# A change to a kernel

A Trainium2 kernel in Tile. Each change is traced through the code before it is run; then its result is given, and at the end why.

## The inputs

The reference program's inputs, by name, type and shape:

~~~text
x: float32 [32, 96, 56, 56]
L0_conv_w1: float32 [576, 96, 1, 1]
L0_conv_g1: float32 [576]
L0_conv_b1: float32 [576]
L0_conv_m1: float32 [576]
L0_conv_v1: float32 [576]
L0_conv_w2: float32 [576, 1, 3, 3]
L0_conv_g2: float32 [576]
L0_conv_b2: float32 [576]
L0_conv_m2: float32 [576]
L0_conv_v2: float32 [576]
L0_conv_se_w1: float32 [24, 576, 1, 1]
L0_conv_se_b1: float32 [24]
L0_conv_se_w2: float32 [576, 24, 1, 1]
L0_conv_se_b2: float32 [576]
L0_conv_w3: float32 [96, 576, 1, 1]
L0_conv_g3: float32 [96]
L0_conv_b3: float32 [96]
L0_conv_m3: float32 [96]
L0_conv_v3: float32 [96]
L1_conv_ln_g: float32 [2, 96]
L1_conv_ln_b: float32 [2, 96]
L1_conv_in_w: float32 [2, 96, 384]
L1_conv_conv_w: float32 [2, 192, 4]
L1_conv_conv_b: float32 [2, 192]
L1_conv_xproj_w: float32 [2, 192, 38]
L1_conv_dt_w: float32 [2, 6, 192]
L1_conv_dt_b: float32 [2, 192]
L1_conv_A_log: float32 [2, 192, 16]
L1_conv_Dp: float32 [2, 192]
L1_conv_out_w: float32 [2, 192, 96]
L1_conv_gp_w: float32 [96, 96]
L1_conv_gp_b: float32 [96]
L1_conv_fus_w: float32 [96, 192]
L1_conv_fus_b: float32 [96]
L1_conv_bn_g: float32 [96]
L1_conv_bn_b: float32 [96]
~~~

## The kernel

This version passes the check below. Parts that the changes do not touch are left out, as marked.

~~~python
import math
from contextlib import ExitStack
import numpy as np
import concourse.bass as bass
import concourse.tile as tile
from concourse import bass_isa, mybir
from concourse._compat import with_exitstack
from concourse.masks import make_identity
F32 = mybir.dt.float32
AF = mybir.ActivationFunctionType
ALU = mybir.AluOpType
AX = mybir.AxisListType
PSUM = bass.MemoryType.PSUM
DRAM = bass.MemoryType.DRAM
EPS = 1e-5
B, C, H, W = 32, 96, 56, 56
L = H * W
HID, RED = 576, 24
NCT = 5
CTP = [128, 128, 128, 128, 64]
NL, NS, DIN, RANK, KC = 2, 16, 192, 6, 4
LC = 784
HB = LC // 2
LP = 512
NQ = L // LC
RB = HB // W
DG = 8
DB, SN = 32, 4
SG = NS // SN
NB = DIN // 64
NT = 2 * NB * SG
TK = 112
NK = LC // TK
ROUND = 12582912.0
PE_TILES = (0, 1)
FOLD = NCT - 1
SEEN = [(ct, r) for ct in PE_TILES for r in range(4)] + [(ct, 0) for ct in range(NCT) if ct not in PE_TILES]
NSEE = len(SEEN)
G1, B1, M1, V1, G2, B2, M2, V2, SEB2, TAP = 0, 1, 2, 3, 4, 5, 6, 7, 8, 9
NHP = TAP + 9
G3, B3, M3, V3, GPB, FUSB, BNG, BNB, LNG, LNB = 0, 1, 2, 3, 4, 5, 6, 7, 8, 10
NCP = 12
@with_exitstack
def conv_mamba_kernel(ctx, tc, a, out):
    nc = tc.nc
    v, s, g, pe, sp = nc.vector, nc.scalar, nc.gpsimd, nc.tensor, nc.sync
    const = ctx.enter_context(tc.tile_pool(name="const", bufs=1))
    dram = ctx.enter_context(tc.tile_pool(name="dram", bufs=1, space=DRAM))
    def halves(ap):
        return ap.rearrange("p (a l) -> p a l", a=2)
    x1d = [out[b] for b in range(B)]
    pred = [dram.tile([C, L], F32, name=f"pred{b}", tag=f"pred{b}") for b in range(B)]
    def load(name, shape):
        t = const.tile(list(shape), F32, name=name, tag=name)
        sp.dma_start(t, a[name])
        return t
    cp = load("cp", [C, NCP])
    epsc = const.tile([128, 1], F32, name="epsc", tag="epsc")
# ... lines 59 to 61 left out
    g2 = const.tile([C, B], F32, name="g2", tag="g2")
    stats = const.tile([C, 2, B * NQ * 2], F32, name="stats", tag="stats")
    pivot = const.tile([C, 1], F32, name="pivot", tag="pivot")
    def bn_fold(pool, gam, bet, mean, var, p, n, name):
        inv = pool.tile([p, n], F32, name=f"inv{name}", tag=f"inv{name}")
        sh = pool.tile([p, n], F32, name=f"sh{name}", tag=f"sh{name}")
        s.activation(inv, var, AF.Sqrt, bias=epsc[:p])
        v.reciprocal(inv, inv)
        v.tensor_mul(inv, inv, gam)
        v.tensor_mul(sh, mean, inv)
        v.tensor_sub(sh, bet, sh)
        return inv, sh
    with ExitStack() as ph:
        wts = ph.enter_context(tc.tile_pool(name="l0w", bufs=1))
        small = ph.enter_context(tc.tile_pool(name="l0s", bufs=2))
        xin = ph.enter_context(tc.tile_pool(name="l0x", bufs=3))
        hp3 = ph.enter_context(tc.tile_pool(name="l0hp", bufs=1))
        hid = ph.enter_context(tc.tile_pool(name="l0h", bufs=13))
        xo = ph.enter_context(tc.tile_pool(name="l0o", bufs=2))
        dps = ph.enter_context(tc.tile_pool(name="l0d", bufs=4, space=PSUM))
        mm = ph.enter_context(tc.tile_pool(name="mm", bufs=2, space=PSUM))
        def banks(name):
            return mm.tile([128, 2, 512], F32, name=name, tag="mm")
        def loadw(name, shape):
            t = wts.tile(list(shape), F32, name=name, tag=name)
            sp.dma_start(t, a[name])
            return t
        def wtile(name, shape):
            return wts.tile(list(shape), F32, name=name, tag=name)
        NPER = 3 + C + RED
# ... lines 92 to 99 left out
        def fake_quant(w, p, shape, name):
            mx = small.tile([p, 1], F32, name=f"mx{name}", tag=f"mx{name}", bufs=1)
            sc = small.tile([p, 1], F32, name=f"sc{name}", tag=f"sc{name}", bufs=1)
            rs = small.tile([p, 1], F32, name=f"rs{name}", tag=f"rs{name}", bufs=1)
            q = small.tile([p, *shape], F32, name=f"q{name}", tag=f"q{name}", bufs=1)
# ... lines 105 to 114 left out
        xs, maps, h2s, pools, se = {}, {}, {}, {}, {}
        def load_x(b):
            if b < B:
                xs[b] = xin.tile([C, L], F32, name=f"x{b}", tag="x")
                sp.dma_start(xs[b], a["x"][b])
# ... lines 120 to 129 left out
        turn = wtile("turn", [128, NSEE, NPER])
# ... lines 131 to 141 left out
        def folded(name, t):
            to = wtile(name, [128, t.shape[-1]])
            for h in range(2):
                sp.dma_start(to[h * 64 : h * 64 + 64], t[:64])
            return to
# ... lines 147 to 158 left out
        diag = wtile("diag", [128, len(PE_TILES), 9, 32])
# ... lines 160 to 162 left out
        NHB = 3
        hpad = []
        for i in range(NHB):
            t = hp3.tile([128, H + 2, W + 2], F32, name=f"hpad{i}", tag=f"hpad{i}")
            v.memset(t, 0.0)
            hpad.append(t)
        hfold = hp3.tile([128, H // 2 + 2, W + 2], F32, name="hfold", tag="hfold")
# ... lines 170 to 210 left out
        def h2(b, ct, half):
            t = h2s[b, ct, half] = hid.tile([128, 4, HB], F32, name=f"h2_{b}_{ct}_{half}", tag="h2")
            return t
        def pooled(b, ct, r, half):
            if b not in pools:
                pools[b] = small.tile([128, 2, NSEE], F32, name=f"pool{b}", tag="pool", bufs=3)
            return pools[b][:, half, SEEN.index((ct, r)) : SEEN.index((ct, r)) + 1]
        def taps_pe(b, ct, half):
# ... lines 219 to 221 left out
            ps = [dps.tile([128, 512], F32, name=f"dw_{b}_{ct}_{half}_{r}", tag="dw") for r in range(4)]
# ... lines 223 to 233 left out
            for r in range(4):
# ... lines 235 to 237 left out
                )
        def taps_dve(b, ct, half, ts):
            if not 0 <= b < B:
                return
# ... lines 242 to 245 left out
            for t in ts:
# ... lines 247 to 252 left out
                else:
                    v.scalar_tensor_tensor(acc, src, tap, acc, ALU.mult, ALU.add)
        def taps_fold(b, ts):
            if not 0 <= b < B:
                return
# ... lines 258 to 267 left out
        def silu_dve(b, ct, half):
            if not 0 <= b < B:
                return
            e = SEEN.index((ct, 0))
            t = h2s[b, ct, half]
            s.activation(t, t, AF.Silu, bias=tsh[:, e], scale=tinv[:, e], accum_out=pooled(b, ct, 0, half))
        def squeeze(b):
            if not 0 <= b < B:
                return
            d = se[b] = {}
            hsum = d["hsum"] = small.tile([128, NSEE], F32, name=f"hsum{b}", tag="hsum")
            pool = pools.pop(b)
            v.tensor_add(hsum[:, : NSEE - 1], pool[:, 0, : NSEE - 1], pool[:, 1, : NSEE - 1])
            v.tensor_copy(hsum[:, NSEE - 1 :], pool[:, 0, NSEE - 1 :])
        def excite1(b):
            if not 0 <= b < B:
                return
            d = se[b]
            p1 = banks(f"se1_{b}")
            for e in range(NSEE):
                pe.matmul(p1[:RED, 0, 0:1], tsew1[:, e, :], d["hsum"][:, e : e + 1], start=e == 0, stop=e == NSEE - 1)
            s1 = d["s1"] = small.tile([RED, 1], F32, name=f"s1_{b}", tag="s1")
            s.activation(s1, p1[:RED, 0, 0:1], AF.Silu, bias=seb1, scale=1.0 / L)
        def excite2(b):
            if not 0 <= b < B:
                return
            d = se[b]
            p2 = banks(f"se2_{b}")
            for e in range(NSEE):
                pe.matmul(p2[:, 0, e : e + 1], tsew2[:, e, :], d["s1"], start=True, stop=True)
            gate = d["gate"] = small.tile([128, NSEE], F32, name=f"gate{b}", tag="gate")
            v.tensor_add(gate, tseb.rearrange("p e o -> p (e o)"), p2[:, 0, :NSEE])
            s.activation(gate, gate, AF.Sigmoid)
        def gated_w3(b):
            if not 0 <= b < B:
                return
            w3s = se[b]["w3s"] = small.tile([128, NSEE, C], F32, name=f"w3s{b}", tag="w3s", bufs=1)
            v.tensor_mul(w3s, tw3, se[b]["gate"].unsqueeze(2).to_broadcast([128, NSEE, C]))
            se[b]["xsum"] = small.tile([C, NQ], F32, name=f"xsum{b}", tag="xsum")
        def project(b, half):
            if not 0 <= b < B:
                return
            w3s = se[b]["w3s"]
            for q in (2 * half, 2 * half + 1):
                ps = banks(f"c3_{b}_{q}")
                for k in range(2):
                    r = 2 * (q - 2 * half) + k
                    for ct in range(NCT):
                        e = SEEN.index((ct, r if ct in PE_TILES else 0))
                        p = slice(half * 64, half * 64 + 64) if ct == FOLD else slice(0, 128)
                        h = h2s[b, ct, 0 if ct == FOLD else half]
                        pe.matmul(ps[:C, k, :HB], w3s[p, e, :], h[p, r, :], start=ct == 0, stop=ct == NCT - 1)
                x1 = se[b]["x1", q] = xo.tile([C, LC], F32, name=f"x1_{b}_{q}", tag="x1")
                s.activation(halves(x1), ps[:C, :, :HB], AF.Identity, bias=sh3, scale=inv3)
                g.tensor_add(x1, x1, xs[b][:, q * LC : (q + 1) * LC])
                sp.dma_start(x1d[b][:, q * LC : (q + 1) * LC], x1)
        def sum_x(b, half):
            if not 0 <= b < B:
                return
            for q in (2 * half, 2 * half + 1):
                v.tensor_reduce(se[b]["xsum"][:, q : q + 1], se[b].pop(("x1", q)), AX.X, ALU.add)
            if half == 1:
                xm = se[b]["xm"] = small.tile([C, 1], F32, name=f"xmean{b}", tag="xmean")
                v.tensor_reduce(xm, se[b]["xsum"], AX.X, ALU.add)
        def global_branch(b):
# ... lines 333 to 337 left out
            gp = small.tile([C, 1], F32, name=f"gp{b}", tag="gp")
# ... lines 339 to 381 left out
    with ExitStack() as ph:
        wts = ph.enter_context(tc.tile_pool(name="l1w", bufs=1))
        dpool = ph.enter_context(tc.tile_pool(name="l1da", bufs=2, space=PSUM))
        cpool = ph.enter_context(tc.tile_pool(name="l1c", bufs=1, space=PSUM))
        ypool = ph.enter_context(tc.tile_pool(name="l1y", bufs=1, space=PSUM))
        pp = ph.enter_context(tc.tile_pool(name="l1p", bufs=2, space=PSUM))
        udram = ph.enter_context(tc.tile_pool(name="l1u", bufs=3, space=DRAM))
        init = ExitStack()
        once = init.enter_context(tc.tile_pool(name="l1i", bufs=1))
        def loadw(name, shape, pool=wts, by=sp):
            t = pool.tile(list(shape), F32, name=name, tag=name)
            by.dma_start(t, a[name])
            return t
        def bank(name):
            return pp.tile([128, 512], F32, name=name, tag="p")
        def wt(shape, tag, bufs, n):
            return work.tile(shape, F32, name=f"{tag}_{n}", tag=tag, bufs=bufs)
        cen = loadw("cen", [C, C])
        mean1 = loadw("mean1", [C, 1])
        inw = loadw("inw", [C, NL, 2 * DIN], once)
        oww = loadw("outw", [C, NL, 2, C], once)
        dpc = loadw("dp", [C, NL, 2, KC + 3], once)
        eye = wts.tile([128, 128], F32, name="eye", tag="eye")
        make_identity(nc, eye)
        rel = wts.tile([128, DB], F32, name="rel", tag="rel")
        v.tensor_reduce(rel, eye.rearrange("p (m s) -> p m s", s=SN), AX.X, ALU.add)
        def pieces():
            for k, c, o, hc, c0 in ((0, 64, 0, 0, 0), (1, DB, 0, 0, 64), (1, DB, DB, 1, 0), (2, 64, 0, 1, DB)):
                for h in range(2):
                    yield slice(h * 64 + o, h * 64 + o + c), k, h, slice(c0, c0 + c), hc
        outw = wts.tile([128, NL, NB, C], F32, name="outw", tag="outwb")
        dp = wts.tile([128, NL, NB, 2], F32, name="dp", tag="dpb")
        for to, k, h, src, hc in pieces():
            sp.dma_start(outw[to, :, k, :], a["outw"][src, :, hc, :])
            s.dma_start(dp[to, :, k, :], a["dp"][src, :, hc, KC + 1 : KC + 3])
        araw = loadw("acol", [128, NL, NT], once, s)
        move = once.tile([128, SG, DG, SN], F32, name="move", tag="move")
        v.tensor_copy(move, eye.rearrange("p (j s d) -> p j d s", j=SG, s=SN))
        acol = wts.tile([128, SG, NL, 2 * NB], F32, name="acol", tag="acolb")
        ps = bank("acol")
        for j in range(SG):
            for m in range(DB // DG):
                pe.matmul(
                    ps[m * 32 : m * 32 + 32, j * NL * 2 * NB : (j + 1) * NL * 2 * NB], move[:, j].rearrange("p d s -> p (d s)"),
                    araw[:, :, m :: DB // DG], start=True, stop=True,
                )
        s.activation(acol, ps[:, : SG * NL * 2 * NB].rearrange("p (j i t) -> p j i t", j=SG, i=NL), AF.Exp)
        v.tensor_scalar(acol, acol, -1.0, None, ALU.mult)
        wz = wts.tile([C + 1, NL, DIN], F32, name="wz", tag="wz")
        wx = wts.tile([C + 1, NL, KC, DIN], F32, name="wx", tag="wx")
        lnb = once.tile([C, NL, C + 1], F32, name="lnb", tag="lnb")
        v.memset(lnb, 0.0)
        inx = once.tile([C + 1, NL, DIN], F32, name="inx", tag="inx")
# ... lines 435 to 455 left out
        wbc = wts.tile([128, NL, NB, 64], F32, name="wbc", tag="wbc")
        g.memset(wbc, 0.0)
        wd = wts.tile([128, NL, NB, 64], F32, name="wd", tag="wd")
        g.memset(wd, 0.0)
        dd = wts.tile([128, NL, NB, 64], F32, name="dd", tag="dd")
        for to, k, h, src, hc in pieces():
# ... lines 462 to 467 left out
        outt = once.tile([C, DIN], F32, name="outt", tag="outt")
# ... lines 469 to 477 left out
        for k in range(NB):
            ps = bank(f"wf_{k}")
            for h in range(2):
                r = slice(h * 64, h * 64 + 64)
                pe.matmul(ps[r, :C], outt[:, k * 64 : k * 64 + 64], fusw[:, 0, :], start=True, stop=True)
            v.tensor_copy(outw[:, NL - 1, k, :], ps[:, :C])
        state = [wts.tile([128, NT], F32, name=f"state{i}", tag=f"state{i}") for i in range(NL)]
        xn = wts.tile([C + 1, KC - 1 + LC], F32, name="xn", tag="xn")
        g.memset(xn[C : C + 1, :], 1.0)
        tails = [wts.tile([C + 1, KC - 1], F32, name=f"tail{i}", tag=f"tail{i}") for i in range(NL)]
        init.close()
        work = ph.enter_context(tc.tile_pool(name="l1", bufs=1))
        MAIN = "natural_log_exp_and_others"
        nch = B * NQ
        TURNS = (range(NK - NK // 2), range(NK - NK // 2, NK))
        units = [(0, 0), (1, 0)]
        for c in range(2, nch):
            units += [(c, 0), (c - 2, 1)]
        units += [(nch - 2, 1), (nch - 1, 1)]
        data = [{} for _ in units]
        seqs = {}
        def through(t, func):
            s.activation(t, t, func)
            s.preload_act_table_set(MAIN)
        both = [slice(h * 64, h * 64 + 64) for h in range(2)]
        def cols(h):
            return slice(h * HB, h * HB + HB)
        def prepare(n):
            c, i = units[n]
            b, q = divmod(c, NQ)
            d = data[n]
            def load():
                if i == 0:
                    seqs[c, 0] = wt([C, LC], "seq0", 3, n)
                    sp.dma_start(seqs[c, 0], x1d[b][:, q * LC : (q + 1) * LC])
            def center(h):
                ps = d["cen", h] = bank(f"cen_{n}_{h}")
                pe.matmul(ps[:C, :HB], cen, seqs[c, i][:, cols(h)], start=True, stop=True)
            def square(h):
                if h == 0:
                    d["sq"] = wt([C, LC], "sq", 1, n)
                s.activation(d["sq"][:, cols(h)], d["cen", h][:C, :HB], AF.Square)
            def variance():
                ps = d["var"] = bank(f"var_{n}")
                for k in range(NK):
                    pe.matmul(ps[:TK, k : k + 1], d["sq"][:, k * TK : (k + 1) * TK], mean1, start=True, stop=True)
            def root():
                va = d["va"] = wt([TK, NK], "va", 1, n)
                rs = d["rs"] = d["var"][:TK, 16 : 16 + NK]
                s.activation(va, d["var"][:TK, :NK], AF.Identity, bias=epsc[:TK])
                s.activation(rs, va, AF.Ln)
                s.activation(rs, rs, AF.Exp, scale=-0.5)
                if q > 0:
                    s.copy(xn[:, : KC - 1], tails[i])
            def newton(step):
                va, rs = d["va"], d["rs"]
                if step == 0:
                    d["nw"] = wt([TK, NK], "nw", 1, n)
                    v.scalar_tensor_tensor(d["nw"], rs, -0.5, va, ALU.mult, ALU.mult)
                if step == 1:
                    v.tensor_mul(d["nw"], d["nw"], rs)
                if step == 2:
                    to = wt([TK, NK], "rs", 1, n)
                    v.scalar_tensor_tensor(to, d["nw"], 1.5, rs, ALU.add, ALU.mult)
                    d["rs"] = to
                    if q == 0:
                        g.memset(xn[:, : KC - 1], 0.0)
            def turn(m):
                ps = d["ct", m] = bank(f"ct_{n}_{m}")
                for k in TURNS[m]:
                    o = (k - TURNS[m][0]) * C
                    pe.matmul(ps[:TK, o : o + C], seqs[c, i][:, k * TK : (k + 1) * TK], cen, start=True, stop=True)
            def normalise(m):
                if m == 0:
                    d["xt"] = wt([TK, NK, C], "xt", 1, n)
                for k in TURNS[m]:
                    o = (k - TURNS[m][0]) * C
                    s.activation(d["xt"][:, k, :], d["ct", m][:TK, o : o + C], AF.Copy, scale=d["rs"][:, k : k + 1])
            def turn_back(h):
                ps = d["xn", h] = bank(f"xn_{n}_{h}")
                for k in range(NK):
                    lo, hi = max(k * TK, h * HB), min((k + 1) * TK, h * HB + HB)
                    if lo < hi:
                        pe.matmul(
                            ps[:C, lo - h * HB : hi - h * HB], d["xt"][:, k, :],
                            eye[:TK, lo - k * TK : hi - k * TK], start=True, stop=True,
                        )
            def normal(h):
                to = xn[:C, KC - 1 + h * HB : KC - 1 + h * HB + HB]
                s.copy(to, d["xn", h][:C, :HB])
            def trail():
                if q + 1 < NQ:
                    s.copy(tails[i], xn[:, LC:])
            def conv(k, taps):
                if taps[0] == 0:
                    d["xs", k] = bank(f"xs_{n}_{k}")
                for o in taps:
                    for h in range(2):
                        pe.matmul(
                            d["xs", k][h * 64 : h * 64 + 64, :HB], wx[:, i, o, k * 64 : k * 64 + 64],
                            xn[:, o + h * HB : o + h * HB + HB], start=o == 0, stop=o == KC - 1,
                        )
            def keep(tag, bufs, ps, k):
                if k == 0:
                    d[tag] = wt([128, NB, HB], tag, bufs, n)
                if tag == "dl":
                    s.activation(d[tag][:, k, :], d[ps, k][:, :HB], AF.Identity, bias=dp[:, i, k, 0:1])
                else:
                    s.copy(d[tag][:, k, :], d[ps, k][:, :HB])
            def gate(k):
                ps = d["zp", k] = bank(f"z_{n}_{k}")
                for h in range(2):
                    pe.matmul(
                        ps[h * 64 : h * 64 + 64, :HB], wz[:, i, k * 64 : k * 64 + 64],
                        xn[:, KC - 1 + h * HB : KC - 1 + h * HB + HB], start=True, stop=True,
                    )
            def project_bc():
                ps = d["bcp"] = bank(f"bc_{n}")
                for k in range(NB):
                    for r in both:
                        pe.matmul(ps[r, :HB], wbc[r, i, k], d["xc"][r, k, :], start=k == 0, stop=k == NB - 1)
            def store_bc():
                bc = d["bcs"] = wt([128, HB], "bcs", 1, n)
                s.copy(bc, d["bcp"][:, :HB])
                d["bc"] = udram.tile([2 * NS, LC], F32, name=f"bcd_{n}", tag="bcd")
                for h in range(2):
                    sp.dma_start(d["bc"][:, cols(h)], bc[h * 64 : h * 64 + 2 * NS, :])
            def project_dt(k):
                ps = d["dtp", k] = bank(f"dt_{n}_{k}")
                for r in both:
                    pe.matmul(ps[r, :HB], wd[r, i, k, :], d["bcs"][r, :], start=True, stop=True)
            def spread(tag, t, ks):
                if tag not in d:
                    d[tag] = udram.tile([DIN, LC], F32, name=f"{tag}d_{n}", tag=f"{tag}d")
                for h in range(2):
                    to = d[tag][:, cols(h)].rearrange("(k m) l -> m k l", k=NB)
                    sp.dma_start(to[:, ks], t[h * 64 : h * 64 + 64, ks])
            def softplus():
                through(d["dl"], AF.Softplus)
                spread("delta", d["dl"], slice(0, NB))
            def bring_x(k):
                d["up", k] = bank(f"up_{n}_{k}")
                s.copy(d["up", k][:, :HB], d["xc"][:, k])
            def input_u(k):
                if k == NB - 1:
                    d["us"] = wt([128, NB, HB], "us", 1, n)
                    g.tensor_mul(d["us"][:, k], d["dl"][:, k], d["xc"][:, k])
                    return
                v.tensor_mul(d["us"][:, k], d["dl"][:, k], d["up", k][:, :HB])
                spread("u", d["us"], slice(0, 1) if k == 0 else slice(1, NB))
            late, then = (9, 4) if n in (3, len(units) - 1) else (0, 0)
            steps = [(-4, load)]
            for h in range(2):
                steps += [(-1 + h + late, lambda h=h: center(h)), (-1 + 1 + h + late, lambda h=h: square(h))]
            steps += [(-1 + 2 + late, variance), (-1 + 3 + late, root), *[(t + late, lambda m=m: newton(m)) for m, t in enumerate((2, 2, 3))]]
            for h in range(2):
                steps += [(7 + h + then, lambda h=h: turn(h)), (8 + h + then, lambda h=h: normalise(h))]
                steps += [(9 + h + then, lambda h=h: turn_back(h)), (10 + h + then, lambda h=h: normal(h))]
            steps += [(11 + 3 + then, trail)]
            for k in range(NB):
                t = (12, 14, 16)[k] + then
                steps += [(t, lambda k=k: conv(k, (0, 1))), (t + 1, lambda k=k: conv(k, (2, 3)))]
                steps += [((14, 16, 18)[k] + then, lambda k=k: keep("xc", 3, "xs", k))]
            steps += [(18.5 + then, lambda: through(d["xc"], AF.Silu)), (20 + then, project_bc), (21 + then, store_bc)]
            for k in range(NB):
                steps += [((17, 19, 21)[k] + then, lambda k=k: gate(k)), ((18, 20, 22)[k] + then, lambda k=k: keep("z", 3, "zp", k))]
                steps += [((22, 22, 23)[k] + then, lambda k=k: project_dt(k)), ((23, 23, 24)[k] + then, lambda k=k: keep("dl", 1, "dtp", k))]
            steps += [(26.5 + then, lambda: through(d["z"], AF.Silu)), (34.5 + then, softplus), (35 + then, lambda: input_u(NB - 1))]
            steps += [(34 + then, lambda: bring_x(0)), (36 + then, lambda: input_u(0))]
            steps += [(38 + then, lambda: bring_x(1)), (39 + then, lambda: input_u(1))]
            return steps
        def finish(n):
            c, i = units[n]
            b, q = divmod(c, NQ)
            d = data[n]
            def project(k):
                if k is None:
                    old = seqs.pop((c, i))
                    through = eye[:C, :C] if i + 1 < NL else fusw[:, 0, :]
                    for h in range(2):
                        d["o", h] = bank(f"o_{n}_{h}")
                        pe.matmul(d["o", h][:C, :HB], through, old[:, cols(h)], start=True, stop=False)
                    return
                for h in range(2):
                    r = slice(h * 64, h * 64 + 64)
                    pe.matmul(d["o", h][:C, :HB], outw[r, i, k, :], d["z"][r, k, :], start=False, stop=k == NB - 1)
            def store(h):
                if i + 1 < NL:
                    if h == 0:
                        seqs[c, i + 1] = wt([C, LC], f"seq{i + 1}", 3, n)
                    s.copy(seqs[c, i + 1][:, cols(h)], d["o", h][:C, :HB])
                    return
                if h == 0:
                    d["pre"] = wt([C, LC], "pre", 1, n)
                at = 2 * c + h
                s.activation(
                    d["pre"][:, cols(h)], d["o", h][:C, :HB], AF.Identity, bias=g2[:, b : b + 1],
                    accum_out=stats[:, 0, at : at + 1],
                )
                if at == 0:
                    s.activation(pivot, stats[:, 0, 0:1], AF.Copy, scale=-1.0 / HB)
                squares = wt([C, HB], "squares", 1, at)
                s.activation(squares, d["pre"][:, cols(h)], AF.Square, bias=pivot, accum_out=stats[:, 1, at : at + 1])
            def count():
                if i + 1 == NL:
                    sp.dma_start(pred[b][:, q * LC : (q + 1) * LC], d["pre"])
                data[n] = {}
            return [
                (4, lambda: [project(k) for k in (None, 0, 1)]), (5, lambda: project(2)),
                (6, lambda: store(0)), (7, lambda: store(1)), (8, count),
            ]
        LAG = 5
        def place(t):
            k, r = divmod(t, 2 * SG)
            return k, r // 2, r % 2
        def fetch(at, tags):
            n, t = divmod(at, NT)
            if not 0 <= n < len(units):
                return
            k, j, p = place(t)
            d = data[n]
            for tag in tags:
                if tag in ("delta", "u"):
                    if j == 0:
                        if p == 0:
                            d[tag, k] = wt([128, 2, LC], f"{tag}b", 2, f"{n}_{t}")
                        to = d[tag, k][:, p, :]
                        c0 = DB * (2 * k + p)
                        sp.dma_start(to, d[tag][c0 : c0 + DB, :].unsqueeze(1).to_broadcast([DB, SN, LC]))
                elif k == 0 and p == 0:
                    to = d[tag, j] = wt([128, LC], tag, 4 if tag == "B" else 5, f"{n}_{t}")
                    c0 = "BC".index(tag) * NS + j * SN
                    sp.dma_start(to, d["bc"][c0 : c0 + SN, :].unsqueeze(0).to_broadcast([DB, SN, LC]))
        das, bxs, hhs, hcs, cps, yps = {}, {}, {}, {}, {}, {}
        def decay(at):
            n, t = divmod(at, NT)
            i, d = units[n][1], data[n]
            k, j, p = place(t)
            das[at] = dpool.tile([128, 2 * 512], F32, name=f"da_{at}", tag="da")
            s.activation(das[at][:, :LC], d["delta", k][:, p, :], AF.Exp, scale=acol[:, j, i, 2 * k + p : 2 * k + p + 1])
        def bring(at):
            n, t = divmod(at, NT)
            k, j, p = place(t)
            if p == 1:
                cps[at] = cpool.tile([128, LP], F32, name=f"cp_{at}", tag="cp")
                s.copy(cps[at], data[n]["C", j][:, :LP])
        def beside(x):
            return x.unsqueeze(1).to_broadcast([128, 2, x.shape[-1]])
        def inject(at):
            n, t = divmod(at, NT)
            k, j, p = place(t)
            if p == 0:
                bx = wt([128, 2, LC], "bx", 3, at)
                g.tensor_mul(bx, data[n]["u", k], beside(data[n]["B", j]))
                for p in range(2):
                    bxs[at + p] = bx[:, p, :]
        def scan(at):
            n, t = divmod(at, NT)
            (c, i), d = units[n], data[n]
            k, j, p = place(t)
            if p == 0:
                hhs[at] = wt([128, 2, LC], "hh", 3, at)
                hcs[at] = wt([128, 2, LC], "hc", 4, at)
            v.tensor_tensor_scan(
                hhs[at - p][:, p, :], das.pop(at)[:, :LC], bxs.pop(at), state[i][:, t : t + 1] if c % NQ else 0.0,
                ALU.mult, ALU.add,
            )
        def product(at):
            if place(at % NT)[2] == 1:
                v.tensor_mul(hcs[at - 1][:, :, :LP], hhs[at - 1][:, :, :LP], beside(cps.pop(at)))
        def rest(at):
            n, t = divmod(at, NT)
            k, j, p = place(t)
            if p == 1:
                g.tensor_mul(hcs[at - 1][:, :, LP:], hhs[at - 1][:, :, LP:], beside(data[n]["C", j][:, LP:]))
        def save(at):
            n, t = divmod(at, NT)
            c, i = units[n]
            if place(t)[2] == 1:
                hh = hhs.pop(at - 1)
                if c % NQ + 1 < NQ:
                    s.copy(state[i][:, t - 1 : t + 1], hh[:, :, LC - 1])
        def reduce(at):
            n, t = divmod(at, NT)
            i, d = units[n][1], data[n]
            k, j, p = place(t)
            if p == 0:
                return
            if j == 0:
                yps[k] = ypool.tile([128, 512], F32, name=f"y_{n}_{k}", tag="y")
                for r in both:
                    pe.matmul(yps[k][r, :HB], dd[r, i, k, :], d["xc"][r, k, :], start=True, stop=False, skip_group_check=True)
            hc = hcs.pop(at - 1)
            for h in range(2):
                for p in range(2):
                    r0 = h * 64 + p * DB
                    pe.matmul(
                        yps[k][r0 : r0 + DB, :HB], rel, hc[:, p, h * HB : h * HB + HB],
                        start=False, stop=j == SG - 1, skip_group_check=True,
                    )
        def gated(at):
            n, t = divmod(at, NT)
            k, j, p = place(t)
            if j == SG - 1 and p == 1:
                d = data[n]
                v.tensor_mul(d["z"][:, k, :], d["z"][:, k, :], yps.pop(k)[:, :HB])
        total = len(units) * NT
        todo, early = {}, {}
        for n in reversed(range(len(units))):
            for t, step in prepare(n):
                (todo if t % 1 == 0 else early).setdefault((n - 2) * NT + math.ceil(t), []).append(step)
            for t, step in finish(n):
                todo.setdefault((n + 1) * NT + t, []).append(step)
        s.preload_act_table_set(MAIN)
        with tc.manual_schedule():
            for at in range(min(todo), total + NT):
                if 0 <= at + 4 < total:
                    inject(at + 4)
                if 0 <= at + 1 < total:
                    decay(at + 1)
                if 0 <= at < total:
                    bring(at)
                for step in early.get(at, ()):
                    step()
                if 0 <= at - LAG - 1 < total:
                    gated(at - LAG - 1)
                if 0 <= at < total:
                    scan(at)
                if 0 <= at - 1 < total:
                    product(at - 1)
                if 0 <= at - 2 < total:
                    save(at - 2)
                if 0 <= at < total:
                    rest(at)
                if 0 <= at - LAG < total:
                    reduce(at - LAG)
                for step in todo.get(at, ()):
                    step()
                fetch(at + 8, ("delta", "u", "C"))
                fetch(at + 9, ("B",))
    with ExitStack() as ph:
        last = ph.enter_context(tc.tile_pool(name="last", bufs=6))
        one = ph.enter_context(tc.tile_pool(name="last1", bufs=1))
        mv = one.tile([C, 2], F32, name="mv", tag="mv")
        off = one.tile([C, 1], F32, name="off", tag="off")
# ... lines 823 to 828 left out
        for b in range(B):
            pre = last.tile([C, L], F32, name=f"lp{b}", tag="lp")
# ... lines 831 to 836 left out
    l1 = {k[len("L1_conv_"):]: x for k, x in f.items() if k.startswith("L1_conv_")}
    def tiles(x):
        x = x.reshape(HID, -1)
        x = np.concatenate([x, np.zeros((NCT * 128 - HID, x.shape[1]), x.dtype)])
        return x.reshape(NCT, 128, -1).transpose(1, 0, 2)
# ... lines 842 to 844 left out
    at = np.arange(128)
# ... lines 846 to 872 left out
def kernel(**inputs):
# ... lines 874 to 877 left out
    for name, x in _layout(inputs).items():
        arrays[f"in_{name}_dram"] = x
        aps[name] = nc.dram_tensor(f"in_{name}_dram", x.shape, mybir.dt.from_np(x.dtype), kind="ExternalInput").ap()
    out = nc.dram_tensor("out_0_dram", (B, C, L), F32, kind="ExternalOutput").ap()
# ... lines 882 to 886 left out
~~~

## The check

Each version is built for the chip and then run in the instruction-level simulator with its race detector on. The run must end, and the outputs must be finite and agree with the reference within bounds. A version can fail by a data race, a semaphore race, a deadlock, NaN or inf, wrong values, a read of memory that it has not written, or a refusal by the build. The simulator fills memory that was never written with NaN and refuses most reads of bytes that still belong to an earlier tile. Tile gives a tile its slot at its first write; tiles of one tag take their slots in the order in which the code first writes them, while other ready work may be reordered; a deadlock over slots is found when the kernel is built. The race detector takes semaphore waits and drains, with what follows from them, as order. Queue order serves between TensorE's matmuls and transposes, except in the row-tile case below; on another engine it does not order a compute instruction's write after an earlier compute instruction's read, whatever the distance. It also counts as data races, when nothing orders them, two engines on one PSUM bank and 32-partition quadrant, reads included; two matmuls from different row tiles of one tiling mode into one bank and quadrant; and two Pool instructions in which different Q7 cores both read or both write the same 16 partitions, the cores being counted from each operand's start partition. A wait on an engine's compute instruction covers its earlier compute instructions. Most reads of SBUF or PSUM bytes last written under another tensor's name are refused, padding included.

## Change 1, to the kernel above

~~~diff
--- before.py
+++ after.py
@@ -21,7 +21,7 @@
 NL, NS, DIN, RANK, KC = 2, 16, 192, 6, 4
 LC = 784
 HB = LC // 2
-LP = 512
+LP = 400
 NQ = L // LC
 RB = HB // W
 DG = 8
@@ -32,6 +32,11 @@
 TK = 112
 NK = LC // TK
 ROUND = 12582912.0
+PEJ = 0
+TB = 120
+TOFF, TCOL, TSZ = (0, 120, 211, 301), (0, 120, 211, 302), (120, 91, 91, 91)
+TW = TCOL[-1] + TSZ[-1]
+TR = 8 * TW
 PE_TILES = (0, 1)
 FOLD = NCT - 1
 SEEN = [(ct, r) for ct in PE_TILES for r in range(4)] + [(ct, 0) for ct in range(NCT) if ct not in PE_TILES]
@@ -404,7 +409,11 @@
         eye = wts.tile([128, 128], F32, name="eye", tag="eye")
         make_identity(nc, eye)
         rel = wts.tile([128, DB], F32, name="rel", tag="rel")
-        v.tensor_reduce(rel, eye.rearrange("p (m s) -> p m s", s=SN), AX.X, ALU.add)
+        v.tensor_reduce(rel, eye.rearrange("p (s m) -> p m s", s=SN), AX.X, ALU.add)
+        bsel = wts.tile([128, 2, SN], F32, name="bsel", tag="bsel")
+        for h in range(2):
+            c0 = h * 64 + PEJ * SN
+            v.tensor_copy(bsel[:, h, :], eye[:, c0 : c0 + SN])
         def pieces():
             for k, c, o, hc, c0 in ((0, 64, 0, 0, 0), (1, DB, 0, 0, 64), (1, DB, DB, 1, 0), (2, 64, 0, 1, DB)):
                 for h in range(2):
@@ -415,16 +424,20 @@
             sp.dma_start(outw[to, :, k, :], a["outw"][src, :, hc, :])
             s.dma_start(dp[to, :, k, :], a["dp"][src, :, hc, KC + 1 : KC + 3])
         araw = loadw("acol", [128, NL, NT], once, s)
-        move = once.tile([128, SG, DG, SN], F32, name="move", tag="move")
-        v.tensor_copy(move, eye.rearrange("p (j s d) -> p j d s", j=SG, s=SN))
+        pick = once.tile([128, NS, 2 * DB - DG], F32, name="pick", tag="pick")
+        v.memset(pick, 0.0)
+        v.tensor_copy(pick[:, :, DB - DG : DB], eye.rearrange("p (s d) -> p s d", s=NS))
         acol = wts.tile([128, SG, NL, 2 * NB], F32, name="acol", tag="acolb")
         ps = bank("acol")
+        na = DB // DG
         for j in range(SG):
-            for m in range(DB // DG):
-                pe.matmul(
-                    ps[m * 32 : m * 32 + 32, j * NL * 2 * NB : (j + 1) * NL * 2 * NB], move[:, j].rearrange("p d s -> p (d s)"),
-                    araw[:, :, m :: DB // DG], start=True, stop=True,
-                )
+            for sg in range(SN):
+                for m in range(na):
+                    pe.matmul(
+                        ps[sg * DB : sg * DB + DB, j * NL * 2 * NB : (j + 1) * NL * 2 * NB],
+                        pick[:, j * SN + sg, (na - 1 - m) * DG : (na - 1 - m) * DG + DB],
+                        araw[:, :, m::na], start=m == 0, stop=m == na - 1, skip_group_check=True,
+                    )
         s.activation(acol, ps[:, : SG * NL * 2 * NB].rearrange("p (j i t) -> p j i t", j=SG, i=NL), AF.Exp)
         v.tensor_scalar(acol, acol, -1.0, None, ALU.mult)
         wz = wts.tile([C + 1, NL, DIN], F32, name="wz", tag="wz")
@@ -484,20 +497,28 @@
         state = [wts.tile([128, NT], F32, name=f"state{i}", tag=f"state{i}") for i in range(NL)]
         xn = wts.tile([C + 1, KC - 1 + LC], F32, name="xn", tag="xn")
         g.memset(xn[C : C + 1, :], 1.0)
+        none = once.tile([TB, TR + 2], F32, name="none", tag="none")
+        v.memset(none, 0.0)
+        zdram = ph.enter_context(tc.tile_pool(name="l1z", bufs=1, space=DRAM))
+        bdiag = [zdram.tile([TB * (TR + 2)], F32, name=f"bdiag{i}", tag=f"bdiag{i}") for i in range(2)]
+        for t in bdiag:
+            sp.dma_start(t.rearrange("(p r) -> p r", p=TB), none)
         tails = [wts.tile([C + 1, KC - 1], F32, name=f"tail{i}", tag=f"tail{i}") for i in range(NL)]
         init.close()
         work = ph.enter_context(tc.tile_pool(name="l1", bufs=1))
         MAIN = "natural_log_exp_and_others"
         nch = B * NQ
         TURNS = (range(NK - NK // 2), range(NK - NK // 2, NK))
-        units = [(0, 0), (1, 0)]
-        for c in range(2, nch):
-            units += [(c, 0), (c - 2, 1)]
-        units += [(nch - 2, 1), (nch - 1, 1)]
+        BACK = 3
+        units = [(c, 0) for c in range(BACK)]
+        for c in range(BACK, nch):
+            units += [(c, 0), (c - BACK, 1)]
+        units += [(c, 1) for c in range(nch - BACK, nch)]
         data = [{} for _ in units]
         seqs = {}
-        def through(t, func):
-            s.activation(t, t, func)
+        def through(ts, func):
+            for t in ts:
+                s.activation(t, t, func)
             s.preload_act_table_set(MAIN)
         both = [slice(h * 64, h * 64 + 64) for h in range(2)]
         def cols(h):
@@ -515,7 +536,7 @@
                 pe.matmul(ps[:C, :HB], cen, seqs[c, i][:, cols(h)], start=True, stop=True)
             def square(h):
                 if h == 0:
-                    d["sq"] = wt([C, LC], "sq", 1, n)
+                    d["sq"] = wt([128, LC], "sx", 1, n)[:C]
                 s.activation(d["sq"][:, cols(h)], d["cen", h][:C, :HB], AF.Square)
             def variance():
                 ps = d["var"] = bank(f"var_{n}")
@@ -549,7 +570,7 @@
                     pe.matmul(ps[:TK, o : o + C], seqs[c, i][:, k * TK : (k + 1) * TK], cen, start=True, stop=True)
             def normalise(m):
                 if m == 0:
-                    d["xt"] = wt([TK, NK, C], "xt", 1, n)
+                    d["xt"] = wt([128, LC], "sx", 1, f"{n}_t")[:TK, : NK * C].rearrange("p (k c) -> p k c", k=NK)
                 for k in TURNS[m]:
                     o = (k - TURNS[m][0]) * C
                     s.activation(d["xt"][:, k, :], d["ct", m][:TK, o : o + C], AF.Copy, scale=d["rs"][:, k : k + 1])
@@ -612,9 +633,39 @@
                 for h in range(2):
                     to = d[tag][:, cols(h)].rearrange("(k m) l -> m k l", k=NB)
                     sp.dma_start(to[:, ks], t[h * 64 : h * 64 + 64, ks])
+            def turn_b():
+                ps = d["bt"] = bank(f"bt_{n}")
+                for b in range(4):
+                    pe.matmul(
+                        ps[: TSZ[b], b * 2 * SN : (b + 1) * 2 * SN], d["bcs"][:, TOFF[b] : TOFF[b] + TSZ[b]],
+                        bsel.rearrange("p h s -> p (h s)"), start=True, stop=True,
+                    )
+            def diagonal():
+                bt = wt([TB, 4, 2, SN], "bt", 1, n)
+                ps = d["bt"][:, : 8 * SN].rearrange("p (b h s) -> p b h s", b=4, h=2)
+                z = TSZ[-1]
+                s.copy(bt[:, 0], ps[:TB, 0])
+                s.copy(bt[:z, 1:], ps[:z, 1:])
+                to = bdiag[n % 2].rearrange("(p r) -> p r", p=TB)[:, :TR].rearrange("p (e h x) -> p e h x", e=2, h=2)
+                for h in range(2):
+                    sp.dma_start(to[:, :, h, :2], bt[:, 0, h].rearrange("p (e s) -> p e s", e=2))
+                    for e in range(2):
+                        sp.dma_start(
+                            to[:z, e, h, 2 * TSZ[0] :].rearrange("p (b y) -> p b y", b=3)[:, :, :2],
+                            bt[:z, 1:, h, 2 * e : 2 * e + 2],
+                        )
+            def turn_u(k):
+                ps = d["utp", k] = bank(f"ut_{n}_{k}")
+                for b in range(4):
+                    pe.transpose(ps[: TSZ[b], b * 128 : b * 128 + 128], d["us"][:, k, TOFF[b] : TOFF[b] + TSZ[b]], eye)
+            def keep_u(k):
+                ut = d["ut", k] = wt([TB, 4, 2, 64], "ut", 3, f"{n}_{k}")
+                ps = d["utp", k].rearrange("p (b h m) -> p b h m", b=4, h=2)
+                z = TSZ[-1]
+                s.copy(ut[:, 0], ps[:TB, 0])
+                s.copy(ut[:z, 1:], ps[:z, 1:])
             def softplus():
-                through(d["dl"], AF.Softplus)
-                spread("delta", d["dl"], slice(0, NB))
+                through([d["dl"]], AF.Softplus)
             def bring_x(k):
                 d["up", k] = bank(f"up_{n}_{k}")
                 s.copy(d["up", k][:, :HB], d["xc"][:, k])
@@ -625,27 +676,28 @@
                     return
                 v.tensor_mul(d["us"][:, k], d["dl"][:, k], d["up", k][:, :HB])
                 spread("u", d["us"], slice(0, 1) if k == 0 else slice(1, NB))
-            late, then = (9, 4) if n in (3, len(units) - 1) else (0, 0)
-            steps = [(-4, load)]
+            steps = [(-14, load)]
             for h in range(2):
-                steps += [(-1 + h + late, lambda h=h: center(h)), (-1 + 1 + h + late, lambda h=h: square(h))]
-            steps += [(-1 + 2 + late, variance), (-1 + 3 + late, root), *[(t + late, lambda m=m: newton(m)) for m, t in enumerate((2, 2, 3))]]
-            for h in range(2):
-                steps += [(7 + h + then, lambda h=h: turn(h)), (8 + h + then, lambda h=h: normalise(h))]
-                steps += [(9 + h + then, lambda h=h: turn_back(h)), (10 + h + then, lambda h=h: normal(h))]
-            steps += [(11 + 3 + then, trail)]
+                steps += [(-10.4 + h, lambda h=h: center(h)), (-9.8 + h, lambda h=h: square(h))]
+            steps += [(-6.4, variance), (-5.8, root), *[(t, lambda m=m: newton(m)) for m, t in enumerate((-5.4, -5.3, -4.9))]]
+            for m in range(2):
+                steps += [(-4.5 + m, lambda m=m: turn(m)), (-3.9 + m, lambda m=m: normalise(m))]
+                steps += [(-2.5 + m, lambda m=m: turn_back(m)), (-1.9 + m, lambda m=m: normal(m))]
+            steps += [(-0.7, trail)]
             for k in range(NB):
-                t = (12, 14, 16)[k] + then
-                steps += [(t, lambda k=k: conv(k, (0, 1))), (t + 1, lambda k=k: conv(k, (2, 3)))]
-                steps += [((14, 16, 18)[k] + then, lambda k=k: keep("xc", 3, "xs", k))]
-            steps += [(18.5 + then, lambda: through(d["xc"], AF.Silu)), (20 + then, project_bc), (21 + then, store_bc)]
+                for taps, t in ((((0, 1), 1.5), ((2, 3), 2.5)), (((0,), 2.6), ((1,), 3.5), ((2, 3), 4.5)), (((0, 1), 9.5), ((2, 3), 10.5)))[k]:
+                    steps += [(t, lambda k=k, taps=taps: conv(k, taps))]
+                steps += [((3.1, 5.1, 11.1)[k], lambda k=k: keep("xc", 3, "xs", k))]
+                steps += [((11.5, 12.5, 13.5)[k], lambda k=k: gate(k)), ((12.2, 13.1, 14.1)[k], lambda k=k: keep("z", 3, "zp", k))]
+            steps += [(17.5, project_bc), (18.1, store_bc), (18.5, turn_b), (19.1, diagonal)]
             for k in range(NB):
-                steps += [((17, 19, 21)[k] + then, lambda k=k: gate(k)), ((18, 20, 22)[k] + then, lambda k=k: keep("z", 3, "zp", k))]
-                steps += [((22, 22, 23)[k] + then, lambda k=k: project_dt(k)), ((23, 23, 24)[k] + then, lambda k=k: keep("dl", 1, "dtp", k))]
-            steps += [(26.5 + then, lambda: through(d["z"], AF.Silu)), (34.5 + then, softplus), (35 + then, lambda: input_u(NB - 1))]
-            steps += [(34 + then, lambda: bring_x(0)), (36 + then, lambda: input_u(0))]
-            steps += [(38 + then, lambda: bring_x(1)), (39 + then, lambda: input_u(1))]
-            return steps
+                steps += [(19.6 + k, lambda k=k: project_dt(k)), (20.2 + k, lambda k=k: keep("dl", 1, "dtp", k))]
+                steps += [((38.6, 46.6, 52.6)[k], lambda k=k: turn_u(k)), ((39.2, 47.2, 53.05)[k], lambda k=k: keep_u(k))]
+            steps += [(32.1, lambda: spread("delta", d["dl"], slice(0, NB))), (33.0, lambda: input_u(NB - 1))]
+            steps += [(33.6, lambda: bring_x(0)), (34.1, lambda: input_u(0))]
+            steps += [(35.2, lambda: bring_x(1)), (36.1, lambda: input_u(1))]
+            bursts = [(15, lambda: through([d["xc"], d["z"]], AF.Silu)), (31, softplus)]
+            return steps, bursts
         def finish(n):
             c, i = units[n]
             b, q = divmod(c, NQ)
@@ -664,7 +716,7 @@
             def store(h):
                 if i + 1 < NL:
                     if h == 0:
-                        seqs[c, i + 1] = wt([C, LC], f"seq{i + 1}", 3, n)
+                        seqs[c, i + 1] = wt([C, LC], f"seq{i + 1}", 4, n)
                     s.copy(seqs[c, i + 1][:, cols(h)], d["o", h][:C, :HB])
                     return
                 if h == 0:
@@ -676,17 +728,16 @@
                 )
                 if at == 0:
                     s.activation(pivot, stats[:, 0, 0:1], AF.Copy, scale=-1.0 / HB)
-                squares = wt([C, HB], "squares", 1, at)
-                s.activation(squares, d["pre"][:, cols(h)], AF.Square, bias=pivot, accum_out=stats[:, 1, at : at + 1])
+                s.activation(d["o", h][:C, :HB], d["pre"][:, cols(h)], AF.Square, bias=pivot, accum_out=stats[:, 1, at : at + 1])
             def count():
                 if i + 1 == NL:
                     sp.dma_start(pred[b][:, q * LC : (q + 1) * LC], d["pre"])
                 data[n] = {}
             return [
-                (4, lambda: [project(k) for k in (None, 0, 1)]), (5, lambda: project(2)),
-                (6, lambda: store(0)), (7, lambda: store(1)), (8, count),
+                (5.5, lambda: [project(k) for k in (None, 0, 1)]), (6.5, lambda: project(2)),
+                (7.1, lambda: store(0)), (8.1, lambda: store(1)), (9, count),
             ]
-        LAG = 5
+        LAG = 4
         def place(t):
             k, r = divmod(t, 2 * SG)
             return k, r // 2, r % 2
@@ -703,18 +754,45 @@
                             d[tag, k] = wt([128, 2, LC], f"{tag}b", 2, f"{n}_{t}")
                         to = d[tag, k][:, p, :]
                         c0 = DB * (2 * k + p)
-                        sp.dma_start(to, d[tag][c0 : c0 + DB, :].unsqueeze(1).to_broadcast([DB, SN, LC]))
-                elif k == 0 and p == 0:
-                    to = d[tag, j] = wt([128, LC], tag, 4 if tag == "B" else 5, f"{n}_{t}")
+                        sp.dma_start(to, d[tag][c0 : c0 + DB, :].unsqueeze(0).to_broadcast([SN, DB, LC]))
+                elif tag == "diag":
+                    if t == 0:
+                        to = d["diag"] = wt([TB, TR], "diag", 1, n)
+                        sp.dma_start(to, bdiag[n % 2][: TB * TR].rearrange("(p r) -> p r", p=TB))
+                elif k == 0 and p == 0 and (tag, j) != ("B", PEJ):
+                    to = d[tag, j] = wt([128, LC], tag, 3 if tag == "B" else 4, f"{n}_{t}")
                     c0 = "BC".index(tag) * NS + j * SN
-                    sp.dma_start(to, d["bc"][c0 : c0 + SN, :].unsqueeze(0).to_broadcast([DB, SN, LC]))
+                    sp.dma_start(to, d["bc"][c0 : c0 + SN, :].unsqueeze(1).to_broadcast([SN, DB, LC]))
         das, bxs, hhs, hcs, cps, yps = {}, {}, {}, {}, {}, {}
+        def by_pe(at):
+            return place(at % NT)[1] == PEJ
+        def lend(at):
+            if by_pe(at) and at % 2 == 0:
+                to = wt([128, 2, LC], "bx", 3, at)
+                for p in range(2):
+                    das[at + p] = to[:, p, :]
         def decay(at):
             n, t = divmod(at, NT)
             i, d = units[n][1], data[n]
             k, j, p = place(t)
-            das[at] = dpool.tile([128, 2 * 512], F32, name=f"da_{at}", tag="da")
-            s.activation(das[at][:, :LC], d["delta", k][:, p, :], AF.Exp, scale=acol[:, j, i, 2 * k + p : 2 * k + p + 1])
+            if not by_pe(at):
+                das[at] = dpool.tile([128, 2 * 512], F32, name=f"da_{at}", tag="da")[:, :LC]
+            s.activation(das[at], d["delta", k][:, p, :], AF.Exp, scale=acol[:, j, i, 2 * k + p : 2 * k + p + 1])
+        def fill(at):
+            n, t = divmod(at, NT)
+            d = data[n]
+            k, j, p = place(t)
+            ps = dpool.tile([128, 2 * 512], F32, name=f"bp_{at}", tag="da")
+            bxs[at] = ps[:, :LC]
+            dg = d["diag"].rearrange("p (e h x s) -> p e h x s", e=2, h=2, s=2)
+            for h in range(2):
+                for b in range(4):
+                    z, o, x = TSZ[b], h * HB + TOFF[b], TCOL[b]
+                    for sg in range(SN):
+                        pe.matmul(
+                            ps[sg * DB : sg * DB + DB, o : o + z], d["ut", k][:z, b, h, p * DB : p * DB + DB],
+                            dg[:z, sg // 2, h, x : x + z, sg % 2], start=True, stop=True, skip_group_check=True,
+                        )
         def bring(at):
             n, t = divmod(at, NT)
             k, j, p = place(t)
@@ -726,7 +804,7 @@
         def inject(at):
             n, t = divmod(at, NT)
             k, j, p = place(t)
-            if p == 0:
+            if p == 0 and j != PEJ:
                 bx = wt([128, 2, LC], "bx", 3, at)
                 g.tensor_mul(bx, data[n]["u", k], beside(data[n]["B", j]))
                 for p in range(2):
@@ -737,9 +815,8 @@
             k, j, p = place(t)
             if p == 0:
                 hhs[at] = wt([128, 2, LC], "hh", 3, at)
-                hcs[at] = wt([128, 2, LC], "hc", 4, at)
             v.tensor_tensor_scan(
-                hhs[at - p][:, p, :], das.pop(at)[:, :LC], bxs.pop(at), state[i][:, t : t + 1] if c % NQ else 0.0,
+                hhs[at - p][:, p, :], das.pop(at), bxs.pop(at), state[i][:, t : t + 1] if c % NQ else 0.0,
                 ALU.mult, ALU.add,
             )
         def product(at):
@@ -749,6 +826,7 @@
             n, t = divmod(at, NT)
             k, j, p = place(t)
             if p == 1:
+                hcs[at - 1] = wt([128, 2, LC], "hc", 3, at)
                 g.tensor_mul(hcs[at - 1][:, :, LP:], hhs[at - 1][:, :, LP:], beside(data[n]["C", j][:, LP:]))
         def save(at):
             n, t = divmod(at, NT)
@@ -783,18 +861,33 @@
                 v.tensor_mul(d["z"][:, k, :], d["z"][:, k, :], yps.pop(k)[:, :HB])
         total = len(units) * NT
         todo, early = {}, {}
-        for n in reversed(range(len(units))):
-            for t, step in prepare(n):
-                (todo if t % 1 == 0 else early).setdefault((n - 2) * NT + math.ceil(t), []).append(step)
+        for n in range(len(units)):
+            steps, bursts = prepare(n)
+            for t, step in steps:
+                todo.setdefault((n - 2) * NT + math.floor(t), []).append((t % 1, step))
+            for t, step in bursts:
+                early.setdefault((n - 2) * NT + t, []).append(step)
             for t, step in finish(n):
-                todo.setdefault((n + 1) * NT + t, []).append(step)
+                todo.setdefault((n + 1) * NT + math.floor(t), []).append((t % 1, step))
+        for items in todo.values():
+            items.sort(key=lambda x: x[0])
+        def ahead(at):
+            return (2, 1) if at % NT == 0 else (4, 3)
         s.preload_act_table_set(MAIN)
         with tc.manual_schedule():
+            from concourse.tile import free_sbuf_bytes_per_partition as _f
             for at in range(min(todo), total + NT):
+                for m in (2, 4):
+                    if 0 <= at + m < total and by_pe(at + m) and (at + m) % 2 == 0 and ahead(at + m)[0] == m:
+                        lend(at + m)
                 if 0 <= at + 4 < total:
                     inject(at + 4)
-                if 0 <= at + 1 < total:
+                if 0 <= at + 1 < total and not by_pe(at + 1):
                     decay(at + 1)
+                for x in range(at, at + 5):
+                    pair = x // 2 * 2
+                    if 0 <= x < total and by_pe(x) and pair - ahead(pair)[x - pair] == at:
+                        decay(x)
                 if 0 <= at < total:
                     bring(at)
                 for step in early.get(at, ()):
@@ -809,12 +902,18 @@
                     save(at - 2)
                 if 0 <= at < total:
                     rest(at)
+                if 0 <= at + 1 < total and by_pe(at + 1):
+                    fill(at + 1)
                 if 0 <= at - LAG < total:
                     reduce(at - LAG)
-                for step in todo.get(at, ()):
+                for _, step in todo.get(at, ()):
                     step()
-                fetch(at + 8, ("delta", "u", "C"))
+                fetch(at + 9, ("delta",))
+                fetch(at + 8, ("u",))
                 fetch(at + 9, ("B",))
+                fetch(at + 5, ("C",))
+                fetch(at + 7, ("diag",))
+            print("FREE", _f(tc))
     with ExitStack() as ph:
         last = ph.enter_context(tc.tile_pool(name="last", bufs=6))
         one = ph.enter_context(tc.tile_pool(name="last1", bufs=1))
~~~

### Trace

1. Hunks in order.
 - `LP = 400` moves the product/rest split. New PEJ, TB, TOFF, TCOL, TSZ, TW, TR.
 - `rel`, `bsel`, `pick`, `acol`: partition layout goes from (d s) to (s d).
 - `none`, `zdram`, `bdiag`: zeroed DRAM images.
 - `BACK = 3` changes `units`; `through` takes a list.
 - `sq` and `xt` share tag "sx".
 - `turn_b`, `diagonal`, `turn_u`, `keep_u` are new.
 - The step table is rewritten; load moves from -4 to -14, and `late, then` goes.
 - seq1 has 4 slots; the squares go to PSUM; finish is retimed; LAG is 4.
 - fetch gains "diag"; B has 3 slots and C has 4.
 - `lend`, `fill` and changed `decay`, `inject`; hc has 3 slots, allocated in `rest`.
 - Loop order and fetch leads change, and a print is added.

2. Layout. `eye.rearrange("p (s m) -> p m s", s=SN)` still ends in s, so AX.X sums over s and rel[p, m] is 1 where p mod 32 = m. For `acol`, the window `(na - 1 - m) * DG` puts the identity columns 24..31 at output rows m*8..m*8+7, which gives row sg*32 + m*8 + d. The delta, B and C broadcasts use the same (s, d) order. This closes.

3. Diagonal image. TW = 302 + 91 = 393, TR = 3144. Writes go at row pitch 3146 and reads at pitch 3144, so row p shifts right by 2p, which is x = p. The furthest write is offset 2358 + 240 + 364 + 1 = 2963 with p = 90; 2963 + 180 = 3143, the last element of that row. `none` covers all 120*3146 elements, so every element read has been written. Closes.

4. `fill` and PSUM. For h = 1, b = 0 the columns are 392..511, the next block starts at 512, and the last ends at 784, so no matmul crosses a bank. Column 301 of a half is written twice, by blocks 2 and 3, each with start=True and the same product, so the result stands. The Trainium skill's PSUM page says first_mm clears bits and not data, so earlier columns survive. Contraction rows start at 0 throughout, so there are no differing row tiles. `ut` rows beyond z are not read. Pools hold 4 + 1 + 1 + 2 = 8 banks. Closes.

5. bx slots. At step 22 pair 22 is live, and inject(26) and lend(24) take the other two; pair 20 was scanned at 20 and 21. At step 4 the live pairs are 4 and 6, and lend(8) takes the third. At 6, inject(10) follows the scans of 4 and 5. Three slots are enough.

6. Other lifetimes, per 24-step unit. C: 2j-5 to 2j+17, 22 steps, four slots for four j. B has three j left, for three slots. diag: written at -7, last fill emitted at 16, next write at 17. deltab: last decay at 8k+6, its slot rewritten at 8k+7. hc: allocated at x, freed at x+4, three slots. These close tightly, in program order.

7. Space. Printed l1 tiles come to about 189,856 bytes in work and 19,350 in wts; printed const adds about 2,300, about 211,500 of about 212,800. The left-out const and weight lines prevent a final total. The margin is thin and stays open. The print and its import rest on an unseen helper.

8. seq1. The writer of (0, 0) is n = 0 with stores at 31 and 32; unit 4 = (0, 1) centres at 48-11 = 37. At the end, (127, 0) is n = 251 and (127, 1) is n = 255: stores end at 252*24+8, centre at 252*24+13. Slots: the fifth seq1 write is n = 5 at 151; the first release is unit 4 at 125. Closes.

9. seq0 is still `wt([C, LC], "seq0", 3, n)`. Is a fourth tile asked for too early? With BACK = 3, `units` begins (0,0), (1,0), (2,0), (3,0), (0,1). Loads come at (n-2)*24-14: n = 0 at -62, n = 1 at -38, n = 2 at -14, n = 3 at 10. The first tile's last read is `pe.matmul(d["o", h][:C, :HB], through, old[:, cols(h)], ...)` in finish(0), at 24 + floor(5.5) = 29. So at step 10 all three slots are held, and load(3) waits for a TensorE instruction written 19 steps later. Before the change unit 3 was (0, 1), which loads nothing, and the fourth seq0 load (n = 4) came at 44, after 28.

10. Can that wait resolve? load(3) is `sp.dma_start(seqs[c, 0], ...)`. The sp instructions behind it include `fetch(at + 9, ("delta",))` at 15 for pair 24 and `fetch(at + 7, ("diag",))` at 17 for unit 1. `fill(24)` is emitted at 23 and reads d["diag"] of unit 1; it stands on TensorE before the project of step 29. decay(24), on ScalarE at 22, needs the delta of 15. Thus load(3) waits for project at 29, project sits behind fill(24), fill(24) waits for the diag DMA, and the diag DMA sits behind load(3) on sp. The waits close a cycle, given that `tc.manual_schedule()` keeps each engine's code order.

11. Does it occur elsewhere? n = 5 loads at 58 and the slot of n = 1 frees at 53; n = 7 loads at 106 and n = 2 frees at 77. Later layer-0 units come every 48 steps with a life of about 91, so two or three are live. Only the opening fails. The other loop-carried tiles hold: ut is written at 39, 47, 53 and read until 48, 56, 64 with three slots; z lives 66 of 72; xc 66 of 72; us runs from 33 to 52, rewritten at 57.

12. bank("p") rotation. var is held from 17.6 to 19.1 while bc (17.5 to 18.1) and bt (18.5 to 19.1) pass through the other slot. The two "o" banks open at 5.5, after conv(1) is kept at 5.1 and keep_u(2) has run at 5.05. No second cycle.

13. Weighing. Layout, diagonal, PSUM and the other slots hold. The fourth seq0 tile at step 10 needs a slot that frees only at step 29, and sp work between those steps feeds the TensorE instructions ahead of that release. With code order kept this is certain and is met at build. It would dissolve only if the scheduler moved sp's other DMAs ahead of the load. The tight SBUF total is the lesser risk. The forecast is a slot deadlock.

Verdict before the run: it deadlocks (chance of passing: 25 in 100).

### Result

The version deadlocked.

~~~text
DeadlockException: Deadlock detected!
Tile seq0_3_28715 (needed by I-28716, InstDMACopy from kernel.py::533) is waiting for a slot of tag 'seq0' of pool 'l1' (bufs=3); all of that tag's slots are held by seq0_0_28034, seq0_1_28117, seq0_2_28269.
If the tiles on a line above must be live at the same time, raise bufs= for their tag or give some of them another tag.
  line 981, in kernel: with tile.TileContext(nc) as tc:
~~~

## Trying a fix

Steps 9 and 10 found this. The message's `seq0_3` is load(3) at step 10; holders `seq0_0`, `seq0_1` and `seq0_2` live to 29, 53 and 77. `BACK = 3` needs four; the four "seq1" slots stay empty until 31, so sharing one tag supplies it.

~~~diff
--- before.py
+++ after.py
@@ -530,5 +530,5 @@
             def load():
                 if i == 0:
-                    seqs[c, 0] = wt([C, LC], "seq0", 3, n)
+                    seqs[c, 0] = wt([C, LC], "seq", 6, f"{n}_0")
                     sp.dma_start(seqs[c, 0], x1d[b][:, q * LC : (q + 1) * LC])
             def center(h):
@@ -717,5 +717,5 @@
                 if i + 1 < NL:
                     if h == 0:
-                        seqs[c, i + 1] = wt([C, LC], f"seq{i + 1}", 4, n)
+                        seqs[c, i + 1] = wt([C, LC], "seq", 6, f"{n}_{i + 1}")
                     s.copy(seqs[c, i + 1][:, cols(h)], d["o", h][:C, :HB])
                     return
~~~

Four tiles are live at step 10, five at 58, 79 and 103, six at 106. In the steady state lives of 91 and 166 steps recur every 48, so six slots cover them, each freed earlier in code order. The total drops by one slot, 3,136 bytes, where a fourth "seq0" slot would strain the space. The distinct suffixes keep names apart. A race or stale read in the new diagonal path, which this build never reached, is the remaining risk. Chance of passing: 72 in 100.

The patched version passed the check.

The run confirms that the slots suffice and that the new diagonal path passes; the patched version was not run on a chip. The patch cures the fault and keeps `BACK = 3`. It gives up the separate tags and one of seven slots: all six are live at step 106, so later loads have less slack after the release that frees their slot. A fourth "seq0" slot was not tried.

## Why change 1 failed

The rule is that a tile takes a slot at its first write, in code order within its tag, so the last read that frees the slot must not depend on that write. The check's text gives it. Before the change the second-layer unit (0, 1) stood at n = 3 and loaded nothing; the fourth load came only after the first tile's release. A shared tag starts unit 3 in a slot still unused.

On a chip. The build stops while the instructions are being ordered, so no program exists and nothing reaches a chip.

The trace in hindsight. The forecast was right, by the real cause. Steps 9 and 10 decided it. Step 13 has one false sentence: moving sp's other DMAs ahead of the load would not dissolve the deadlock, because `center(0)` of unit 3, at step 13 on TensorE, reads the load's own tile ahead of the project of step 29. Step 10 missed that shorter cycle and gave only the one through `fill(24)`. Step 11 also counts too high where it says that two or three later layer-0 tiles are live: a life of 91 steps that recurs every 48 leaves one or two live, and three only until step 77. Its conclusion that only the opening fails stands.

Step 10 assumed that code order is kept on each engine; the deadlock agrees with that without printing the cycle. Step 7 left the SBUF total open because of left-out lines. The patched version fits, but with 3,136 bytes less, so it does not settle the total of the version as changed. It keeps the print and its import, which settles that doubt. The slot counts of steps 5, 6 and 11 for the tags that the patch leaves alone agree with the pass. Step 8's four slots for seq1 were not tested separately, since seq1 now shares six with seq0.

To carry over. When a change lengthens a software pipeline's opening or moves its loads earlier, write out the first units' load and last-read steps and count live tiles against `bufs`. Where the count is too high, the write waits, and it deadlocks if the release it waits for in turn depends on that write. A steady state that fits does not cover the opening, and under `tc.manual_schedule()`, which keeps each engine's code order, a load waiting for a slot also holds the DMAs behind it on its engine.
